# Order of the U/V building stages (make, high, middle, low part) inside each slot of the first attention chunk, on VectorE and ScalarE

A Trainium2 kernel in raw Bass, reviewed for correctness before it was run.

## The reference

~~~python
import numpy as np
import jax
import jax.numpy as jnp
def _softmax(x, axis=-1):
    return jax.nn.softmax(x, axis=axis)
def _gelu(x):
    return jax.nn.gelu(x, approximate=True)
def _silu(x):
    return jax.nn.silu(x)
def _sigmoid(x):
    return jax.nn.sigmoid(x)
def _layernorm(x, axis=-1, eps=1e-05):
    m = jnp.mean(x, axis=axis, keepdims=True)
    v = jnp.var(x, axis=axis, keepdims=True)
    return (x - m) / jnp.sqrt(v + eps)
def _scatter_add(tgt, idx, src, axis=0):
    return tgt.at[idx].add(src)
def _segment_sum(src, seg, n):
    return jax.ops.segment_sum(src, seg, n)
kernel_name = 'mk_adj_ffn_d1_adj_r2_3ee162'
def setup_inputs(seed: int=0):
    np.random.seed(seed)
    _w = jnp.asarray
    def _rec_inputs():
        import jax
        import jax.numpy as jnp
        _gk = jax.random.key(seed)
        x = -0.0002928 + 1 * jax.random.normal(jax.random.fold_in(_gk, 1), (2048, 512), jnp.float32)
        _w = (1.0 + jnp.arange(2048, dtype=jnp.float32)) ** (-0.5)
        _w = _w / _w.mean()
        _pij = jnp.clip(0.00390625 * _w[:, None] * _w[None, :], 0.0, 1.0)
        _a = jax.random.uniform(jax.random.fold_in(_gk, 2), (2048, 2048)) < _pij
        _af = _a.astype(jnp.float32)
        adj = _af
        return (x, adj)
    x, adj = _rec_inputs()
    def _L0_gnn_setup():
        import jax, jax.numpy as jnp
        import numpy as np
        N = 2048
        D_IN = 512
        H = 16
        DH = D_IN // H
        ALPHA = 0.2
        MASK_VAL = -65500.0
        key = jax.random.key(seed)
        ks = jax.random.split(key, 7)
        x = jax.random.normal(ks[0], (N, D_IN), dtype=jnp.float32)
        adj = jax.random.randint(ks[1], (N, N), 0, 2).astype(jnp.float32)
        s = 1.0 / np.sqrt(D_IN)
        W_seq = jax.random.normal(ks[2], (D_IN, D_IN), dtype=jnp.float32) * s
        a1 = jax.random.normal(ks[3], (DH,), dtype=jnp.float32) / np.sqrt(DH)
        a2 = jax.random.normal(ks[4], (DH,), dtype=jnp.float32) / np.sqrt(DH)
        W_out = jax.random.normal(ks[5], (D_IN, D_IN), dtype=jnp.float32) * s
        b_out = jax.random.normal(ks[6], (D_IN,), dtype=jnp.float32) * 0.01
        return {'x': x, 'adj': adj, 'W_seq': W_seq, 'a1': a1, 'a2': a2, 'W_out': W_out, 'b_out': b_out}
    _L0_gnn_all = _L0_gnn_setup()
    _L0_gnn_in = {k: v for k, v in _L0_gnn_all.items() if k in ('W_seq', 'a1', 'a2', 'W_out', 'b_out')}
    del _L0_gnn_all
    def _L0_ffn_setup():
        import jax, jax.numpy as jnp
        import numpy as np
        B, S, D = (4, 1024, 512)
        E, H, K = (8, 1024, 2)
        key = jax.random.key(seed)
        k_x, k_g, k1, k2, k3 = jax.random.split(key, 5)
        x = jax.random.normal(k_x, (B, S, D), dtype=jnp.float32)
        Wg = jax.random.normal(k_g, (E, D), dtype=jnp.float32) * 0.02
        W1 = jax.random.normal(k1, (E, H, D), dtype=jnp.float32) * 0.02
        W2 = jax.random.normal(k2, (E, H, D), dtype=jnp.float32) * 0.02
        W3 = jax.random.normal(k3, (E, D, H), dtype=jnp.float32) * 0.02
        return {'x': x, 'Wg': Wg, 'W1': W1, 'W2': W2, 'W3': W3}
    _L0_ffn_all = _L0_ffn_setup()
    _L0_ffn_in = {k: v for k, v in _L0_ffn_all.items() if k in ('Wg', 'W1', 'W2', 'W3')}
    del _L0_ffn_all
    return {'x': x, 'adj': adj, 'L0_gnn_W_seq': _L0_gnn_in['W_seq'], 'L0_gnn_a1': _L0_gnn_in['a1'], 'L0_gnn_a2': _L0_gnn_in['a2'], 'L0_gnn_W_out': _L0_gnn_in['W_out'], 'L0_gnn_b_out': _L0_gnn_in['b_out'], 'L0_ffn_Wg': _L0_ffn_in['Wg'], 'L0_ffn_W1': _L0_ffn_in['W1'], 'L0_ffn_W2': _L0_ffn_in['W2'], 'L0_ffn_W3': _L0_ffn_in['W3']}
def reference(x, adj, L0_gnn_W_seq, L0_gnn_a1, L0_gnn_a2, L0_gnn_W_out, L0_gnn_b_out, L0_ffn_Wg, L0_ffn_W1, L0_ffn_W2, L0_ffn_W3):
    import jax
    import jax.numpy as jnp
    def _L0_gnn_ref(x, adj, W_seq, a1, a2, W_out, b_out):
        import jax, jax.numpy as jnp
        import numpy as np
        N = 2048
        D_IN = 512
        H = 16
        DH = D_IN // H
        ALPHA = 0.2
        MASK_VAL = -65500.0
        seq = (x @ W_seq).reshape(N, H, DH)
        score1 = jnp.einsum('nhd,d->hn', seq, a1)
        score2 = jnp.einsum('nhd,d->hn', seq, a2)
        scores = score1[:, :, None] + score2[:, None, :]
        scores = jax.nn.leaky_relu(scores, negative_slope=ALPHA)
        scores = scores + (1.0 - adj)[None, :, :] * MASK_VAL
        attn = jax.nn.softmax(scores, axis=-1)
        hidden = jnp.einsum('hij,jhd->ihd', attn, seq).reshape(N, D_IN)
        hidden = hidden @ W_out + b_out
        return jax.nn.elu(hidden)
    def _L0_ffn_ref(x, Wg, W1, W2, W3):
        import jax, jax.numpy as jnp
        import numpy as np
        B, S, D = (4, 1024, 512)
        E, H, K = (8, 1024, 2)
        scores = jnp.einsum('bsd,ed->bse', x, Wg)
        topk_scores, topk_idx = jax.lax.top_k(scores, K)
        topk_probs = jax.nn.softmax(topk_scores, axis=-1)
        gating = jnp.sum(jax.nn.one_hot(topk_idx, E, dtype=x.dtype) * topk_probs[..., None], axis=-2)
        h1 = jnp.einsum('bsd,ehd->bseh', x, W1)
        h2 = jnp.einsum('bsd,ehd->bseh', x, W2)
        hidden = jax.nn.silu(h1) * h2
        expert_out = jnp.einsum('bseh,edh->bsed', hidden, W3)
        y = jnp.einsum('bse,bsed->bsd', gating, expert_out)
        return y
    x = x + _L0_gnn_ref(_layernorm(x, axis=-1), adj, L0_gnn_W_seq, L0_gnn_a1, L0_gnn_a2, L0_gnn_W_out, L0_gnn_b_out)
    x = x + _L0_ffn_ref(_layernorm(x, axis=-1)[None], L0_ffn_Wg, L0_ffn_W1, L0_ffn_W2, L0_ffn_W3)[0]
    return x
_drawn_inputs = setup_inputs
def setup_inputs(seed=0):
    import zlib
    import numpy as np
    out = dict(_drawn_inputs(seed))
    spreads = {}
    factors = {'L0_gnn_b_out': 6.431}
    for name, (base, spread) in spreads.items():
        noise = np.random.default_rng([zlib.crc32(name.encode()), seed]).standard_normal(out[name].shape)
        drawn = base * np.exp(spread * noise) if base else spread * noise
        out[name] = jnp.asarray(drawn.astype(out[name].dtype))
    for name, factor in factors.items():
        out[name] = (out[name] * factor).astype(out[name].dtype)
    return out
~~~

## The kernel before

This version deadlocked:

~~~text
DeadlockException: Deadlock detected!
simulate(): machine quiescent with 11 timeline(s) still parked — deadlock:
  core 0 I-243: parked on SemWait { wait: SyncWait { sync_type: semaphore, id: 138, ant_name: Some("uv_ready"), wait_mode: sem_ge_imm, wait_value: Some(3), wait_reg: None }, receive_overhead_ns: 11 }
  core 0 I-2738: parked on SemWait { wait: SyncWait { sync_type: semaphore, id: 142, ant_name: Some("mask_ready"), wait_mode: sem_ge_imm, wait_value: Some(4), wait_reg: None }, receive_overhead_ns: 0 }
  core 0 I-3183: parked on SemWait { wait: SyncWait { sync_type: semaphore, id: 149, ant_name: Some("adj_ok"), wait_mode: sem_ge_imm, wait_value: Some(8), wait_reg: None }, receive_overhead_ns: 8 }
  core 0 I-3329: parked on SemWait { wait: SyncWait { sync_type: semaphore, id: 134, ant_name: Some("seq_used"), wait_mode: sem_ge_imm, wait_value: Some(5), wait_reg: None }, receive_overhead_ns: 8 }
  core 0 I-3331: parked on DeviceAcquire { device: Engine { engine: Activation, component: WAIT_STAGE }, role: OTHER, parts: DeviceParts { mask: 65535, mode: 0 } }
  core 0 I-3334: parked on DeviceAcquire { device: Engine { engine: Activation, component: WAIT_STAGE }, role: OTHER, parts: DeviceParts { mask: 65535, mode: 0 } }
  core 0 I-4879: parked on DeviceAcquire { device: Engine { engine: PE, component: WAIT_STAGE }, role: OTHER, parts: DeviceParts { mask: 65535, mode: 0 } }
[cut]
~~~

Parts that the change does not touch are left out, as marked.

~~~python
import concourse.bass as bass
from concourse import mybir
from contextlib import ExitStack
F32 = mybir.dt.float32
F32R = mybir.dt.float32r
F8 = mybir.dt.float8e5
U8 = mybir.dt.uint8
BF16 = mybir.dt.bfloat16
I32 = mybir.dt.int32
ALU = mybir.AluOpType
ACT = mybir.ActivationFunctionType
AX = mybir.AxisListType
P = 128
N, D = 2048, 512
H, DH = 16, 32
E, HID = 8, 1024
KT = D // P
NT = N // P
CH = 512
NC = N // CH
TPC = CH // P
Q = DH + 1
Q2 = 2 * Q
PARTS = 3
EPS = 1e-5
BIG = float(2 ** 60)
HG = 4
NG = H // HG
UT = 4
UPG = NT // UT
BJ = 4
NB = NT // BJ
SLOTS = NB * H
RING = 8
ON_ACT = 3
ONE8 = 0x3C
AVS = 5
TILE_BYTES = 6 * D * 4
XT_REST = (KT * N + KT * D - TPC * D - KT * D - D) * 4 - TILE_BYTES
SETUP_AT = (TILE_BYTES + XT_REST + 2 * UT * HG * Q2 * 4 + 2 * NT * H * 4 + 2 * NT * CH
            + NT * H * PARTS * Q2 * 2 + 4 * NT * H * 4)
UN = E * HID // P
GH = 2
GPE = HID // P // GH
GROUPS = UN // GH
WU = 2 * KT * P + D
def build(nc, x, adjT, W_seq, a1, a2, W_out, b_out, WgT, ffn_w, out):
    ctx = ExitStack()
    with ctx:
        def keep(name, shape, dt, where=None):
            return (where or ctx).enter_context(nc.sbuf_tensor(name, shape, dt))
        def sem(name):
            return ctx.enter_context(nc.semaphore(name))
        s1_rows = nc.dram_tensor("s1_rows", [NC * H, CH], F32, kind="Internal").ap()
        x2_dram = nc.dram_tensor("x2_dram", [NT - TPC, P, D], F32, kind="Internal").ap()
        xh_dram = nc.dram_tensor("xh_dram", [NC - 1, P, KT, CH], F32, kind="Internal").ap()
        xl_dram = nc.dram_tensor("xl_dram", [NC - 1, P, KT, CH], F32, kind="Internal").ap()
# ... lines 58 to 65 left out
        bank = [ctx.enter_context(nc.psum_tensor(f"bank{i}", [P, 512], F32)) for i in range(8)]
# ... lines 67 to 80 left out
        A = ExitStack()
# ... lines 82 to 125 left out
        B = ctx
# ... lines 127 to 139 left out
        XH = [keep(f"XH{c}", [P, KT, CH], F32R, B) for c in range(NC)]
        XL = [keep(f"XL{c}", [P, KT, CH], F32R, B) for c in range(NC)]
# ... lines 142 to 227 left out
        Z_ALL, X_ALL, N_ALL, C_ALL = 2, 5, 4, 6
        TR, PR = bank[6], bank[7]
        C_LAST, T_LAST = NC - 1, NT - TPC
        HIDDEN_DONE = C_ALL * NG * NC
        LAST_VAR = 4 * TPC + 1
        V32 = lambda ap: ap.bitcast(I32)
        TAKE = {NB * h + NB - 1 + 6: h for h in range(H)}
        AV_DONE = [-(-NT * (p + 1) // AVS) - 1 for p in range(NT)]
        TAKE_AV = {t + 6: p for p, t in enumerate(AV_DONE)}
        COMBINE = {NB * HG * (g + 1) - 1 + 7: g for g in range(NG)}
        TR1 = {8: 0, 9: 1, 16: 2, 17: 3}
        HIDT = {14: 0, 15: 1, 22: 2, 23: 3}
        PROJ = {24 + 8 * k: k for k in range(TPC)}
        TOK_Z = {30 + 8 * k: k for k in range(TPC)}
        TOK_EXP = {31 + 8 * k: k for k in range(TPC)}
        TOK_X = {32 + 8 * k: k for k in range(TPC)}
        TOK_N = {34 + 8 * k: k for k in range(TPC)}
        TR2 = {35 + 8 * k: k for k in range(TPC)}
        TOK_HL = {min(41 + 8 * k, SLOTS - 1): k for k in range(TPC)}
        DEGREES = 58
        MAKE_AT = {n: (NT // AVS) * (n - UPG) + (n - UPG) * (NT % AVS) // AVS + 2 for n in range(UPG, UPG * NG)}
        SEQ = {at - 6: n for n, at in MAKE_AT.items()}
        MAKE_AT.update({UPG - 2: 0, UPG - 1: 1})
        MAKE = {at: n for n, at in MAKE_AT.items()}
        HI = REST = {at + 1: n for n, at in MAKE_AT.items()}
        MID = LOW = {at + 2: n for n, at in MAKE_AT.items()}
# ... lines 254 to 260 left out
        GATE_EXP = 13
        SU = [0]
# ... lines 263 to 333 left out
        def _(dve):
            dve.wait_ge(const_ok, 1)
            setup_vector(dve)
            def uv_make(n):
# ... lines 338 to 349 left out
                last.then_inc(seq_used, 1)
            def uv_rest(n, low):
                part = uv[:, unit(n)[0], unit(n)[1], :]
                k = 1 if low else 0
# ... lines 354 to 370 left out
                h, b = n // NB, n % NB
                dve.wait_ge(relu_ready, SLOTS * c + n + 1)
                for k in range(ON_ACT, BJ):
                    nc.vector.tensor_scalar(mask[:, n % RING, k, :].bitcast(U8), s1_bc[:, h % HG, :],
                                            s2_neg[:, BJ * b + k, h:h + 1], float(ONE8),
                                            ALU.is_gt, ALU.mult).then_inc(cmp_ready, 1)
                dve.wait_ge(cmp_ready, (BJ - ON_ACT) * (SLOTS * c + n + 1))
                m = V32(mask[:, n % RING])
                last = nc.vector.tensor_tensor(m, m, V32(adj[:, BJ * b:BJ * (b + 1), :]), ALU.bitwise_and)
                last.then_inc(mask_ready, 1)
            def take_sums(c, h):
                dve.wait_ge(batch_done, NB * (H * c + h + 1) + RING)
                for q in range(2):
                    last = nc.vector.tensor_reduce(
                        sums[:, 2 * q:2 * q + 2, h % HG, :],
                        bank[2 * (h % 2) + q][:, 0:2 * PARTS * Q2].rearrange("p (t r q) -> p t q r", t=2, r=PARTS),
                        axis=AX.X, op=ALU.add)
                last.then_inc(sums_free, 1)
            def take_av(c, p):
                g, t = p // TPC, p % TPC
                dve.wait_ge(av_ready, NT * c + p + 1)
                nc.vector.tensor_reduce(
                    av[:, g % 2, t],
                    bank[4 + p % 2][:, 0:HG * PARTS * Q].rearrange("p (h r q) -> p h q r", h=HG, r=PARTS),
                    axis=AX.X, op=ALU.add).then_inc(av_free, 1)
            def combine(c, g):
                n = C_ALL * (NG * c + g)
                a, u, v = av[:, g % 2], sums[:, :, :, 0:Q], sums[:, :, :, Q:Q2]
                ra, rc = (f[:, bass.ds(TPC * c, TPC), HG * g:HG * (g + 1)].unsqueeze(3).broadcast_to([P, TPC, HG, Q])
                          for f in (row_a, row_c))
                dve.wait_ge(sums_free, HG * (NG * c + g + 1) + 2)
                dve.sem_inc(held, 1)
                nc.vector.tensor_tensor(a, a, v, ALU.subtract).then_inc(comb, 1)
                nc.vector.tensor_tensor(u, u, ra, ALU.mult).then_inc(comb, 1)
                dve.wait_ge(comb, n + 1)
                nc.vector.tensor_tensor(a, a, rc, ALU.mult).then_inc(comb, 1)
                dve.wait_ge(comb, n + 3)
                nc.vector.tensor_tensor(a, a, u, ALU.add).then_inc(comb, 1)
                dve.wait_ge(comb, n + 4)
                nc.vector.reciprocal(rden[:], a[:, :, :, DH]).then_inc(comb, 1)
                dve.wait_ge(comb, n + 5)
                dve.wait_ge(tok_tr1, TPC * c + 1)
                nc.vector.tensor_tensor(hid[:, :, D // NG * g:D // NG * (g + 1)].rearrange("p t (h d) -> p t h d", d=DH),
                                        a[:, :, :, 0:DH], rden[:].unsqueeze(3).broadcast_to([P, TPC, HG, DH]),
                                        ALU.mult).then_inc(comb, 1)
            def token_z(T):
                dve.wait_ge(tok_proj, T + 1)
                nc.vector.tensor_tensor(z[:], PR[:], b_row[:], ALU.add).then_inc(tok_z, 1)
                dve.wait_ge(tok_z, Z_ALL * T + 1)
                nc.vector.tensor_scalar(ez[:], z[:], 0.0, None, ALU.min).then_inc(tok_z, 1)
            def token_x(T):
                n = X_ALL * T
                dve.wait_ge(tok_exp, T + 1)
                nc.vector.scalar_tensor_tensor(ez[:], z[:], 0.0, ez[:], ALU.max, ALU.add).then_inc(tok_x, 1)
                dve.wait_ge(tok_x, n + 1)
                dve.wait_ge(xt_in, 16 * (T + 1))
                nc.vector.scalar_tensor_tensor(xt[:], ez[:], -1.0, xt[:], ALU.add, ALU.add).then_inc(tok_x, 1)
                dve.wait_ge(tok_x, n + 2)
                nc.vector.bn_stats(bst[:], xt[:]).then_inc(tok_x, 1)
                dve.wait_ge(tok_x, n + 3)
                dve.sem_inc(held, 1)
                nc.vector.bn_aggr(mv[:], bst[:]).then_inc(tok_x, 1)
                dve.wait_ge(tok_x, n + 4)
                nc.vector.tensor_scalar(rs[:, 0:1], mv[:, 1:2], EPS, None, ALU.add).then_inc(tok_x, 1)
            def token_norm(T):
                n = N_ALL * T
                dve.wait_ge(tok_rs, T + 1)
                nc.vector.scalar_tensor_tensor(rs[:, 2:3], rs[:, 1:2], rs[:, 1:2], rs[:, 0:1],
                                               ALU.mult, ALU.mult).then_inc(tok_n, 1)
                dve.wait_ge(tok_n, n + 1)
                nc.vector.tensor_scalar(rs[:, 2:3], rs[:, 2:3], -0.5, 1.5, ALU.mult, ALU.add).then_inc(tok_n, 1)
                dve.wait_ge(tok_n, n + 2)
                nc.vector.tensor_tensor(rs[:, 3:4], rs[:, 1:2], rs[:, 2:3], ALU.mult).then_inc(tok_n, 1)
                dve.wait_ge(tok_n, n + 3)
                nc.vector.tensor_scalar(xn[:], xt[:], mv[:, 0:1], rs[:, 3:4], ALU.subtract, ALU.mult).then_inc(tok_n, 1)
            def token_low(T):
                dve.wait_ge(tok_xh, T + 1)
                nc.vector.tensor_tensor(xl[:], TR[:].rearrange("p (k i) -> p k i", k=KT), xh[:].bitcast(F32),
                                        ALU.subtract).then_inc(tok_low, 1)
            def chunk(c):
                first = isinstance(c, int)
                T = TPC * (c - 1)
                fix_adj(c)
                for n in range(SLOTS):
                    masks(c, n)
                    if n + SLOTS in TAKE and not first:
                        take_sums(c - 1, TAKE[n + SLOTS])
                    if n in TAKE:
                        take_sums(c, TAKE[n])
                    if n in TAKE_AV:
                        take_av(c, TAKE_AV[n])
                    if n + SLOTS in COMBINE and not first:
                        combine(c - 1, COMBINE[n + SLOTS])
                    if n in COMBINE:
                        combine(c, COMBINE[n])
                    if not first:
                        if n in TOK_Z:
                            token_z(T + TOK_Z[n])
                        if n in TOK_X:
                            token_x(T + TOK_X[n])
                        if n in TOK_N:
                            token_norm(T + TOK_N[n])
                        if n in TOK_HL:
                            token_low(T + TOK_HL[n])
                    else:
                        if n in MAKE:
                            uv_make(MAKE[n])
                        if n in REST:
                            uv_rest(REST[n], False)
                        if n in LOW:
                            uv_rest(LOW[n], True)
            uv_make(0)
            uv_make(1)
            for low in (False, True):
                for n in range(2):
                    uv_rest(n, low)
            chunk(0)
            with dve.Fori(1, NC) as c:
                chunk(c)
            for h in (H - 2, H - 1):
                take_sums(NC - 1, h)
            combine(NC - 1, NG - 1)
            def split_lo(u, s, par):
                dve.wait_ge(w_hi_ok, u + 1)
                nc.vector.tensor_tensor(w_lo[par][:, s, :], w_raw[:, s, :], w_hi[par][:, s, :].bitcast(F32),
                                        ALU.subtract).then_inc(w_lo_ok, 1)
            def make_gates():
                G = [0]
                def gstep(ins):
                    ins.then_inc(gate_dve, 1)
                    G[0] += 1
                    dve.wait_ge(gate_dve, G[0])
                b8 = lambda r: top[:, r, :].unsqueeze(2).broadcast_to([P, NT, E])
                dve.wait_ge(const_ok, 1 + E)
                rk = rank[:].unsqueeze(1).broadcast_to([P, NT, E])
                dve.wait_ge(sc_ready, 1)
                gstep(nc.vector.tensor_copy(sc[:], bank[7][:, 0:NT * E].rearrange("p (t e) -> p t e", e=E)))
                gstep(nc.vector.tensor_reduce(top[:, 0, :], sc[:], axis=AX.X, op=ALU.max))
                for r, eq in ((0, eq1), (1, eq2)):
                    gstep(nc.vector.tensor_tensor(eq[:], sc[:], b8(r), ALU.is_equal))
                    gstep(nc.vector.tensor_tensor(eq[:], eq[:], rk, ALU.mult))
                    gstep(nc.vector.tensor_reduce(top[:, 3, :], eq[:], axis=AX.X, op=ALU.max))
                    gstep(nc.vector.tensor_tensor(eq[:], eq[:], b8(3), ALU.is_equal))
                    if r == 0:
                        gstep(nc.vector.scalar_tensor_tensor(sc[:], eq[:], -3.0e38, sc[:], ALU.mult, ALU.add))
                        gstep(nc.vector.tensor_reduce(top[:, 1, :], sc[:], axis=AX.X, op=ALU.max))
                gstep(nc.vector.tensor_tensor(top[:, 2, :], top[:, 1, :], top[:, 0, :], ALU.subtract))
                assert G[0] == GATE_EXP, G[0]
                dve.wait_ge(gate_exp, 1)
                gstep(nc.vector.tensor_scalar(top[:, 4, :], top[:, 2, :], 1.0, None, ALU.add))
                gstep(nc.vector.reciprocal(top[:, 4, :], top[:, 4, :]))
                gstep(nc.vector.tensor_tensor(top[:, 5, :], top[:, 2, :], top[:, 4, :], ALU.mult))
                gstep(nc.vector.tensor_tensor(eq1[:], eq1[:], b8(4), ALU.mult))
                gstep(nc.vector.tensor_tensor(eq2[:], eq2[:], b8(5), ALU.mult))
                gstep(nc.vector.tensor_tensor(gates[:], eq1[:], eq2[:], ALU.add))
                dve.wait_ge(acc_in, 16)
            def last_z_min(k):
                dve.wait_ge(last_proj, k + 1)
                nc.vector.tensor_tensor(z4[:, k, :], bank[4 + k][:], b_row[:], ALU.add).then_inc(last_z, 1)
                dve.wait_ge(last_z, 2 * k + 1)
                nc.vector.tensor_scalar(ez4[:, k, :], z4[:, k, :], 0.0, None, ALU.min).then_inc(last_z, 1)
            def last_x2(k):
                x2 = acc[:, T_LAST + k, :]
                dve.wait_ge(last_exp, k + 1)
                nc.vector.scalar_tensor_tensor(ez4[:, k, :], z4[:, k, :], 0.0, ez4[:, k, :],
                                               ALU.max, ALU.add).then_inc(last_x, 1)
                dve.wait_ge(last_x, 4 * k + 1)
                dve.wait_ge(last_in, 16)
                nc.vector.scalar_tensor_tensor(x2, ez4[:, k, :], -1.0, x2, ALU.add, ALU.add).then_inc(last_x, 1)
                dve.wait_ge(last_x, 4 * k + 2)
                nc.vector.bn_stats(bst4[:, k, :], x2).then_inc(last_x, 1)
                dve.wait_ge(last_x, 4 * k + 3)
                nc.vector.bn_aggr(mv4[:, k, :], bst4[:, k, :]).then_inc(last_x, 1)
            def last_norm():
                dve.wait_ge(last_x, 4 * TPC)
                nc.vector.tensor_scalar(rs4[:, 0, :], mv4[:, :, 1], EPS, None, ALU.add).then_inc(last_x, 1)
                dve.wait_ge(last_rs, 1)
                y, t = rs4[:, 1, :], rs4[:, 2, :]
                nc.vector.tensor_tensor(t, y, y, ALU.mult).then_inc(last_n, 1)
                dve.wait_ge(last_n, 1)
                nc.vector.scalar_tensor_tensor(t, t, -0.5, rs4[:, 0, :], ALU.mult, ALU.mult).then_inc(last_n, 1)
                dve.wait_ge(last_n, 2)
                nc.vector.scalar_tensor_tensor(rs4[:, 3, :], t, 1.5, y, ALU.add, ALU.mult).then_inc(last_n, 1)
                dve.wait_ge(last_n, 3)
                for k in range(TPC):
                    nc.vector.tensor_scalar(xn4[:, k, :], acc[:, T_LAST + k, :], mv4[:, k, 0:1], rs4[:, 3, k:k + 1],
                                            ALU.subtract, ALU.mult).then_inc(last_n, 1)
            def last_lows():
                for k in range(TPC):
                    dve.wait_ge(last_xh, k + 1)
                    o = slice(k * P, (k + 1) * P)
                    nc.vector.tensor_tensor(XL[C_LAST][:, :, o], bank[4 + k][:].rearrange("p (k i) -> p k i", k=KT),
                                            XH[C_LAST][:, :, o].bitcast(F32), ALU.subtract).then_inc(last_low, 1)
            def hidden(S, par):
                for ht in range(GH):
                    n = GH * S + ht
                    dve.wait_ge(silu_ready, n + 1)
                    dve.wait_ge(h2_ready, n + 1)
                    nc.vector.tensor_tensor(act_g[:, ht, :], act_s[:, ht, :], bank[2 * ht + 1][:],
                                            ALU.mult).then_inc(g_ready, 1)
                    dve.wait_ge(g_ready, n + 1 + GH)
                    dve.wait_ge(y_ready, TPC * (S + 1))
                    nc.vector.tensor_copy(h_hi[:, par, ht, :], act_g[:, ht, :]).then_inc(hi_done, 1)
                    dve.wait_ge(hi_done, n + 1)
                    nc.vector.tensor_tensor(h_lo[:, par, ht, :], act_g[:, ht, :], h_hi[:, par, ht, :].bitcast(F32),
                                            ALU.subtract).then_inc(hid_ready, 1)
            def take_y(S, c, e):
                for tt in range(TPC):
                    t = TPC * c + tt
                    dve.wait_ge(y_ready, TPC * S + tt + 1 + 2 * TPC)
                    nc.vector.scalar_tensor_tensor(acc[:, t, :], bank[4 + tt][:], gates[:, t, bass.ds(e, 1)],
                                                   acc[:, t, :], ALU.mult, ALU.add).then_inc(y_used, 1)
            for k in range(TPC):
                if k < GH:
                    split_lo(k, k, 0)
                last_z_min(k)
# ... lines 587 to 592 left out
            def two_groups(i, last):
                for k in range(2 * NC):
                    grp = 2 * i + k // NC
                    S = 2 * NC * i + k
# ... lines 597 to 601 left out
                    if k % NC < GH and not (last and k >= NC):
                        split_lo(GH * (grp + 1) + k % NC, k % NC, (k // NC + 1) % 2)
            two_groups(0, False)
            with dve.Fori(1, GROUPS // 2 - 1) as i:
                two_groups(i, False)
            two_groups(GROUPS // 2 - 1, True)
        @block.sync
        def _(sp):
# ... lines 610 to 643 left out
            def chunk(c):
                first = isinstance(c, int)
                T = TPC * (c - 1)
# ... lines 647 to 671 left out
            sp.wait_ge(comb, HIDDEN_DONE)
            sp.wait_ge(adj_in, 64 * (NC + 1))
            for i in range(HG):
                sp.wait_ge(s1_in[i], 16 * (NC * H // HG + 1))
            sp.dma_start(acc[:, T_LAST:, :], xv[:, T_LAST:, :]).then_inc(last_in, 16)
            for c in range(C_LAST):
                sp.dma_start(XH[c][:].bitcast(F32), xh_dram[c]).then_inc(XT_in[c], 16)
                sp.dma_start(XL[c][:].bitcast(F32), xl_dram[c]).then_inc(XT_in[c], 16)
            sp.dma_start(acc[:, 0:T_LAST, :], x2_dram.rearrange("t p d -> p t d")).then_inc(acc_in, 16)
            with sp.Fori(1, UN // 2) as i:
                for s in range(2):
                    sp.wait_ge(w_hi_ok, 2 * i + s - 1)
                    sp.wait_ge(w_lo_ok, 2 * i + s - 1)
                    sp.sem_inc(held, 1)
                    sp.dma_start(w_raw[:, s, :], ffn_w[2 * i + s]).then_inc(raw_in[s], 16)
            ov = out.rearrange("(t p) d -> p t d", p=P)
            for c in range(NC):
                sp.wait_ge(y_used, TPC * NC * (GROUPS - 1) + TPC * (c + 1) + 4)
                sp.dma_start(ov[:, TPC * c:TPC * (c + 1), :], acc[:, TPC * c:TPC * (c + 1), :]).then_inc(out_done, 16)
            sp.wait_ge(out_done, 16 * NC)
        @block.gpsimd
        def _(pool):
            adj_v = adjT.rearrange("(j p) i -> p j i", p=P)
            def load_adj(c):
                for q in range(4):
                    pool.dma_start(adj_next[:, 4 * q:4 * q + 4, :],
                                   adj_v[:, 4 * q:4 * q + 4, c * CH:(c + 1) * CH]).then_inc(adj_in, 16)
            nc.gpsimd.memset(ident[:], 0.0).then_inc(su_pool, 1)
            nc.gpsimd.memset(ones[:], 1.0).then_inc(su_pool, 1)
            nc.gpsimd.memset(ones_bf[:], 1.0).then_inc(su_pool, 1)
            nc.gpsimd.memset(minus_half[:], -0.5).then_inc(su_pool, 1)
            pool.wait_ge(su_pool, 4)
            nc.gpsimd.affine_select(out=ident[:], in_=ident[:], compare_op=ALU.not_equal, fill=1.0, base=0,
                                    pattern=[[-1, P]], channel_multiplier=1).then_inc(const_ok, 1)
            for q in range(4):
                pool.wait_ge(su_dve, SU_VAR[q])
                nc.gpsimd.tensor_tensor(rs0[:, 1, 4 * q:4 * q + 4], rs0[:, 0, 4 * q:4 * q + 4],
                                        minus_half[:, 0:4], ALU.pow).then_inc(su_pool, 1)
                if q == 0:
                    load_adj(0)
            def rsqrt(T):
                pool.wait_ge(tok_x, X_ALL * (T + 1))
                nc.gpsimd.tensor_tensor(rs[:, 1:2], rs[:, 0:1], minus_half[:, 0:1], ALU.pow).then_inc(tok_rs, 1)
            for c in range(NC):
                pool.wait_ge(adj_ok, 4 * (c + 1))
                load_adj((c + 1) % NC)
                if c > 0:
                    with pool.Fori(TPC * (c - 1), TPC * c) as T:
                        rsqrt(T)
            pool.wait_ge(last_x, LAST_VAR)
            nc.gpsimd.tensor_tensor(rs4[:, 1, :], rs4[:, 0, :], minus_half[:], ALU.pow).then_inc(last_rs, 1)
            for e in range(E):
                nc.gpsimd.memset(rank[:, e:e + 1], float(E - e)).then_inc(const_ok, 1)
        @block.scalar
        def _(act):
            for t in range(NT):
                act.wait_ge(su_tr, t + 1)
                nc.scalar.copy(xT[:, :, t * P:(t + 1) * P],
                               bank[t % 2][:].rearrange("p (k i) -> p k i", k=KT)).then_inc(su_xT, 1)
                if t % TPC == TPC - 1:
                    c = t // TPC
                    act.wait_ge(su_sT, c + 1)
                    nc.scalar.copy(s21T[:, c * CH:(c + 1) * CH], bank[4 + c % 2][0:2 * H, :]).then_inc(su_sTc, 1)
            act.wait_ge(su_dve, SU_COLS[0])
            nc.scalar.activation(col_B[:], s2c[:], ACT.Exp).then_inc(su_act, 1)
            nc.scalar.activation(col_D[:], s2c[:], ACT.Exp, scale=0.2).then_inc(su_act, 1)
            nc.scalar.activation(row_a[:], ylo[:], ACT.Exp, scale=0.8).then_inc(su_act, 1)
            nc.scalar.activation(row_c[:], y_col[:], ACT.Exp, scale=-0.8).then_inc(su_act, 1)
            def uv_part(n, k):
                act.wait_ge(rest_ready if k else seq_used, n + 1)
                nc.scalar.copy(uv[:, unit(n)[0], unit(n)[1], k * Q2:(k + 1) * Q2],
                               uvf[:, n % 2]).then_inc(mid_ready if k else hi_ready, 1)
            def relus(c, n):
                h, b = n // NB, n % NB
                if b == 0:
                    act.wait_ge(s1_in[h % HG], 16 * (NG * c + h // HG + 1))
                act.wait_ge(batch_done, SLOTS * c + n + 1)
                act.sem_inc(held, 1)
                for k in range(ON_ACT):
                    last = nc.scalar.activation(mask[:, n % RING, k, :], s1_bc[:, h % HG, :], ACT.Relu, scale=BIG,
                                                bias=s2_big[:, BJ * b + k, h:h + 1], saturate=False)
                last.then_inc(relu_ready, 1)
            def hidT_copy(T, k):
                act.wait_ge(tok_tr1, T + 2)
                nc.scalar.copy(hidT[:, k], (TR, PR)[k % 2][:].rearrange("p (k i) -> p k i", k=KT)).then_inc(tok_hidT, 1)
            def elu_exp(T):
                act.wait_ge(tok_z, Z_ALL * (T + 1))
                nc.scalar.activation(ez[:], ez[:], ACT.Exp).then_inc(tok_exp, 1)
            def xh_copy(T):
                act.wait_ge(tok_tr2, T + 1)
                act.wait_ge(xhl_out, 32 * T + 16)
                nc.scalar.copy(xh[:], TR[:].rearrange("p (k i) -> p k i", k=KT)).then_inc(tok_xh, 1)
            def chunk(c):
                first = isinstance(c, int)
                T = TPC * (c - 1)
                for n in range(SLOTS):
                    relus(c, n)
                    if not first:
                        if n in HIDT:
                            hidT_copy(T + HIDT[n], HIDT[n])
                        if n in TOK_EXP:
                            elu_exp(T + TOK_EXP[n])
                        if n in TOK_HL:
                            xh_copy(T + TOK_HL[n])
                    else:
                        if n in HI:
                            uv_part(HI[n], 0)
                        if n in MID:
                            uv_part(MID[n], 1)
            for k in range(2):
                for n in range(2):
                    uv_part(n, k)
            chunk(0)
            with act.Fori(1, NC) as c:
                chunk(c)
            def split_hi(grp, s, par):
                act.wait_ge(raw_in[s], 16 * (grp + 1))
                if not isinstance(grp, int) or grp > 0:
                    act.wait_ge(y_ready, TPC * NC * (grp - 1) + 2 * TPC)
                nc.scalar.copy(w_hi[par][:, s, :], w_raw[:, s, :]).then_inc(w_hi_ok, 1)
            def silu(S):
                for ht in range(GH):
                    n = GH * S + ht
                    act.wait_ge(h1_ready, n + 1)
                    act.wait_ge(g_ready, n + 1)
                    nc.scalar.activation(act_s[:, ht, :], bank[2 * ht][:], ACT.Silu).then_inc(silu_ready, 1)
            for k in range(TPC):
                act.wait_ge(last_tr1, k + 1)
                nc.scalar.copy(hidT[:, k], bank[4 + k][:].rearrange("p (k i) -> p k i", k=KT)).then_inc(last_hidT, 1)
            for i in range(HG):
                act.wait_ge(s1_in[i], 16 * (NC * H // HG + 1))
            for u in range(GH):
                split_hi(0, u, 0)
            for k in range(TPC):
                act.wait_ge(last_z, 2 * (k + 1))
                nc.scalar.activation(ez4[:, k, :], ez4[:, k, :], ACT.Exp).then_inc(last_exp, 1)
            def keep_scores(c):
                act.wait_ge(row_ready, c + 1)
                nc.scalar.copy(scT[:, c * CH:(c + 1) * CH], bank[4 + c % 2][0:E, :]).then_inc(row_kept, 1)
            silu(0)
            for c in range(2):
                keep_scores(c)
            for k in range(TPC):
                act.wait_ge(last_tr2, k + 1)
                nc.scalar.copy(XH[C_LAST][:, :, k * P:(k + 1) * P],
                               bank[4 + k][:].rearrange("p (k i) -> p k i", k=KT)).then_inc(last_xh, 1)
            def two_groups(i, last):
                for k in range(2 * NC):
                    grp = 2 * i + k // NC
                    S = 2 * NC * i + k
                    if not (last and k == 2 * NC - 1):
                        silu(S + 1)
                    if isinstance(i, int) and S == 0:
                        for c in range(2, NC):
                            keep_scores(c)
                        act.wait_ge(gate_dve, GATE_EXP)
                        nc.scalar.activation(top[:, 2, :], top[:, 2, :], ACT.Exp).then_inc(gate_exp, 1)
                    if k % NC < GH and not (last and k >= NC):
                        split_hi(grp + 1, k % NC, (k // NC + 1) % 2)
            two_groups(0, False)
            with act.Fori(1, GROUPS // 2 - 1) as i:
                two_groups(i, False)
            two_groups(GROUPS // 2 - 1, True)
        @block.tensor
        def _(pe):
            mm = nc.tensor.matmul
            pe.sem_inc(batch_done, RING)
            pe.sem_inc(sums_free, 2)
            pe.sem_inc(av_free, 2)
            pe.sem_inc(tok_tr1, 1)
            pe.sem_inc(g_ready, GH)
            pe.sem_inc(y_ready, 2 * TPC)
            pe.sem_inc(y_used, TPC)
            pe.wait_ge(const_ok, 1)
            def project_seq(n):
                g, q = n // UPG, n % UPG
                if g > 0:
                    pe.wait_ge(seq_used, n - 1)
                for i in range(UT):
                    t = UT * q + i
                    for k in range(KT):
                        last = mm(seq_bank(n)[:, i * P:(i + 1) * P], xT[:, k, t * P:(t + 1) * P],
                                  w_seq[:, k, g * P:(g + 1) * P], start=(k == 0), stop=(k == KT - 1))
                last.then_inc(seq_ready, 1)
            def score_rows(c):
                pe.wait_ge(su_dve, SU_W12[0])
                if c >= 2:
                    pe.wait_ge(su_sTc, c - 1)
                for k in range(KT):
                    last = mm(bank[4 + c % 2][0:2 * H, :], w12[:, k, :], xT[:, k, c * CH:(c + 1) * CH],
                              start=(k == 0), stop=(k == KT - 1))
                last.then_inc(su_sT, 1)
            pe.wait_ge(w_in, 64)
            for t in range(NT):
                pe.wait_ge(su_dve, SU_XN[t])
                if t >= 2:
                    pe.wait_ge(su_xT, t - 1)
                for k in range(KT):
                    last = nc.tensor.transpose(bank[t % 2][:, k * P:(k + 1) * P], xall[:, t, k * P:(k + 1) * P], ident[:])
                last.then_inc(su_tr, 1)
                if t % TPC == TPC - 1:
                    c = t // TPC
                    pe.wait_ge(su_xT, t + 1)
                    if c == 0:
                        project_seq(c)
                    score_rows(c)
                    if 0 < c < NC - 1:
                        project_seq(c)
            pe.wait_ge(su_sTc, NC)
            for t in range(NT):
                last = nc.tensor.transpose(bank[0][:, t * 2 * H:(t + 1) * 2 * H], s21T[:, t * P:(t + 1) * P],
                                           ident[0:2 * H, 0:2 * H])
            last.then_inc(su_cols, 1)
            project_seq(UPG - 1)
            pe.wait_ge(su_dve, SU_DIAG[0])
            mm(bank[1][:, 0:H], ones[0:H, :], gdiag[:], start=True, stop=True).then_inc(su_g, 1)
            def degrees(c):
                pe.wait_ge(adj_in, 64 * (c + 1))
# ... lines 890 to 893 left out
            def head_batch(c, n):
# ... lines 895 to 899 left out
                for k in range(BJ):
                    j = BJ * b + k
                    for t in range(TPC):
                        o = (t % 2) * PARTS * Q2
                        last = mm(bank[2 * (h % 2) + t // 2][:, o:o + PARTS * Q2],
                                  mask[:, n % RING, k, t * P:(t + 1) * P], uv[:, j, h, :],
                                  start=(j == 0 and t % 2 == 0), stop=(j == NT - 1), skip_group_check=True)
                last.then_inc(batch_done, 1)
            def adj_v(c, n):
# ... lines 909 to 940 left out
            def chunk(c):
                first = isinstance(c, int)
                T = TPC * (c - 1)
# ... lines 944 to 983 left out
            def three(out_, hi, lo, rhi, rlo, start, stop):
                mm(out_, hi, rhi, start=start, stop=False)
                mm(out_, hi, rlo, start=False, stop=False)
                return mm(out_, lo, rhi, start=False, stop=stop)
            def up(S, grp, par, c):
                if c == 0:
# ... lines 990 to 1050 left out
            def two_groups(i, last):
                for k in range(2 * NC):
                    grp = 2 * i + k // NC
                    S = 2 * NC * i + k
# ... lines 1055 to 1061 left out
                    down(S, grp, (k // NC) % 2, k % 2, k % NC)
            two_groups(0, False)
            with pe.Fori(1, GROUPS // 2 - 1) as i:
                two_groups(i, False)
            two_groups(GROUPS // 2 - 1, True)
def kernel(**inputs):
    import numpy as np
# ... lines 1069 to 1079 left out
    arrays = {k: np.ascontiguousarray(v) for k, v in arrays.items()}
    nc = bacc.Bacc("TRN2", target_bir_lowering=False, num_devices=1, dynamic_dma_scratch_size=4096)
    args = [nc.dram_tensor(k, v.shape, mybir.dt.from_np(v.dtype), kind="ExternalInput").ap() for k, v in arrays.items()]
    args.append(nc.dram_tensor("out", (N, D), F32, kind="ExternalOutput").ap())
# ... lines 1084 to 1087 left out
~~~

## The change

From unit 2 on, each unit of the U/V operand goes through a pipeline spread over the slots of chunk 0: VectorE makes it in fp32, ScalarE and VectorE peel off the high and middle bf16 parts, and VectorE writes the low part. Units share the two-deep scratch `uvf[:, n % 2]`, so a make must follow the low part of the unit two before it. The change runs the stages of one slot oldest unit first: low, rest, make on VectorE, and middle, high on ScalarE. The slot tables and every semaphore count stay as they were.

~~~diff
--- before.py
+++ after.py
@@ -472,14 +472,14 @@
                             token_norm(T + TOK_N[n])
                         if n in TOK_HL:
                             token_low(T + TOK_HL[n])
                     else:
+                        if n in LOW:
+                            uv_rest(LOW[n], True)
+                        if n in REST:
+                            uv_rest(REST[n], False)
                         if n in MAKE:
                             uv_make(MAKE[n])
-                        if n in REST:
-                            uv_rest(REST[n], False)
-                        if n in LOW:
-                            uv_rest(LOW[n], True)
             uv_make(0)
             uv_make(1)
             for low in (False, True):
                 for n in range(2):
@@ -773,12 +773,12 @@
                             elu_exp(T + TOK_EXP[n])
                         if n in TOK_HL:
                             xh_copy(T + TOK_HL[n])
                     else:
+                        if n in MID:
+                            uv_part(MID[n], 1)
                         if n in HI:
                             uv_part(HI[n], 0)
-                        if n in MID:
-                            uv_part(MID[n], 1)
             for k in range(2):
                 for n in range(2):
                     uv_part(n, k)
             chunk(0)
~~~

## The check

The check is the build for the chip, then a run in the instruction-level simulator with its race detector on. The run must end, and the outputs must be finite and agree with the reference within bounds. The ways it can end:

A. it passes
B. a data race: two accesses to the same memory (SBUF, PSUM or DRAM) that nothing orders, a PSUM bank conflict among them
C. a semaphore race: a wait that different increments can meet, or an increment or clear that is not ordered with a wait and can change what the wait sees
D. deadlock or hang: instructions wait on each other for ever, whether the build finds the cycle, the simulator stops, or the run times out
E. NaN or inf turns up in an output or on the way
F. wrong values: finite, but they differ from the reference by more than the check allows
G. a read of memory that was never written or still holds another tile's data, or an access out of bounds
H. the build refuses the kernel: no space, an operand or instruction that the hardware rules do not allow, or a check of the builder such as low-precision accumulation
I. the chip stops the program with an error

## The review, before the run

**What stopped the earlier version.** With `NT // AVS = 3` and `NT % AVS = 1`, `MAKE_AT` for units 4 to 15 is 2, 5, 8, 11, 14, 18, 21, 24, 27, 30, 34, 37. The update adds units 2 and 3 at slots 0 and 1. Slot 2 therefore holds MAKE 4, REST 3 and LOW 2.

`uvf[:, n % 2]` is shared by units 2 and 4. The trace shows a wait on `uv_ready >= 3`, which fits `uv_make(4)` waiting for LOW 2. In the old order LOW 2 came later on the same in-order engine. ScalarE stood at slot 3 on `seq_used >= 5`, which is HI 4, and this agrees.

**New order, slot by slot.**
- Prelude: units 0 and 1 finish, so `seq_used` = 2 and `uv_ready` = 2.
- Slot 0: VectorE runs MAKE 2, so `seq_used` = 3.
- Slot 1: ScalarE HI 2 needs `seq_used` 3. VectorE then runs REST 2, and MAKE 3 finds `uv_ready` 2 and gives `seq_used` 4.
- Slot 2: ScalarE MID 2 needs `rest_ready` 3 from slot 1, and HI 3 needs `seq_used` 4. VectorE runs LOW 2 (`uv_ready` = 3), REST 3 and MAKE 4, which now finds its 3.
- Slot 3: ScalarE MID 3 needs `rest_ready` 4, and HI 4 needs `seq_used` 5. Both came from VectorE slot 2. VectorE runs LOW 3 and REST 4.
- Slot 4: MID 4 and LOW 4.
- From slot 5 the makes are at least three slots apart, so no slot holds two stages and the new order changes nothing there.

Each slot's `relus` and `masks` come before these stages on their engines, so the mask handshake adds no back edge. No cycle remains between the two engines.

**TensorE.** `project_seq(n)` waits for `seq_used >= n - 1`. Unit 6 at slot 2 needs MAKE 4, and unit 7 at slot 5 needs MAKE 5. Neither make needs the PE slot that waits for it.

`SEQ` has keys -4 and -1 for units 4 and 5, which must be issued in code not shown. They need `seq_used` 3 and 4. The old run reached both: ScalarE had passed HI 3, which waits for 4.

The mask ring lets VectorE run eight slots ahead, while `take_sums` and `take_av` lag six. The attention product takes five pieces a slot, so it needs unit 2 at slot 1 and unit 3 at slot 2. Their low parts come at VectorE slots 2 and 3, which need no batch from those PE slots. Later groups start at PE slots 12, 25 and 38, and each unit's LOW falls within reach.

**Races on the scratch.** ScalarE reads `uvf` for HI after `seq_used` and for MID after `rest_ready`. The next make follows `uv_ready`, which follows `mid_ready`. As the Trainium skill's "VectorE: DVE Perf Modes" says, program order on VectorE is not a data fence, but these chains pass through semaphores. Each semaphore has one incrementing engine, and units still arrive in ascending order. `uv` is written once per unit and not reused for another unit.

**Unchanged.** Counts for `relu_ready`, `cmp_ready` and `mask_ready` stay at one per slot, and `SLOTS * c + n + 1` matches. Shapes, dtypes and the arithmetic of the split are untouched. The loop `Fori(1, NC)` skips the edited branch because `first` is false there. The wait in SP on `mask_ready` 4 is released at slot 3.

**Least trust.** The least trusted place is the handover around chunk 0 on TensorE, whose text is partly missing. Units 2 and 3 now stay in PSUM until slots 0 and 1, while `degrees(0)` must run before `fix_adj(0)`. If `degrees(0)` uses a bank that holds unit 2 or 3 without a wait, values would be lost.

The old trace shows only that this does not block. It does not show that the banks are disjoint. Waits on `uv_ready` inside `adj_v` are likewise assumed, though the later units could not work without them. Code after chunk 0 was not reached by the old run.

Chances: A 70%, B 8%, C 2%, D 9%, E 1%, F 6%, G 3%, H 1%, I 0%.

Forecast: A

## The result

The version passed the check.

## Why

**The knot in the earlier version.** `MAKE_AT` puts unit 4 at slot 2, and the update puts units 2 and 3 at slots 0 and 1. `REST` is one slot after a make, and `LOW` two. Slot 2 of chunk 0 thus holds MAKE 4, REST 3 and LOW 2 on VectorE.

In the old code, `uv_make` stood first in the slot, `uv_rest(..., False)` second and `uv_rest(..., True)` third. The waiter, MAKE 4, came before the holder, LOW 2, on the same in-order engine. MAKE 4 needs LOW 2 because both units use the same half of `uvf[:, n % 2]`.

The tool text fits: one timeline was parked on `uv_ready` with wait value 3, and units 0 and 1 had brought the count to 2. Another was parked on `seq_used` with 5. That fits `uv_part(4, 0)`, ScalarE's HI 4 at slot 3, which waits for MAKE 4. `project_seq(6)` on TensorE waits for the same value, but the parked id, I-3329, stands just before I-3331 and I-3334, which are parked on the Activation wait stage. The wait inside `uv_make` and the increment of `uv_ready` are in lines left out, so their place is inferred from these values.

**Why the new order ends.** In slot 2, VectorE now runs LOW 2, REST 3, MAKE 4.
- LOW 2 needs MID 2, which ScalarE runs in slot 2 after `rest_ready` 3 from VectorE's slot 1.
- REST 3 needs HI 3, also in ScalarE's slot 2, after `seq_used` 4 from VectorE's slot 1.
- MAKE 4 then finds `uv_ready` 3.

In slot 3, ScalarE's MID 3 and HI 4 depend on VectorE's slot 2, and VectorE's LOW 3 and REST 4 depend on them. From unit 4 on, makes are at least three slots apart, so from slot 5 no slot holds two stages.

**The scratch.** HI reads after `last.then_inc(seq_used, 1)`, and MID reads after `rest_ready`. The next make of the same half follows the low part of the older unit. Units still arrive in ascending order on each engine, so `n + 1` still names the right unit. The values are unaffected, since each unit goes through the same operations.

**TensorE.** `pe.sem_inc(batch_done, RING)` gives ScalarE eight slots before it needs a batch, and no `take_sums` or `take_av` falls before slot 9. VectorE therefore needs no finished batch to reach slots 2 and 3, where units 2 and 3 become ready for TensorE. The passing run confirms that the left-out lines, among them those issuing units 4 and 5, fit this order.

**Slips that would break it.**
- With `MID` and `LOW` at `at + 3`, LOW 2 would fall at slot 3, after MAKE 4 at slot 2. No order inside a slot could then help (not run).
- Swapping only the ScalarE lines would leave MAKE 4 before LOW 2 and the same deadlock (not run).

**What is not settled.** By the count, VectorE's swap alone would end the deadlock: with the old ScalarE order, HI 3 and MID 2 both still complete in slot 2. No run separates the two halves. The pass shows no race in the banks used by `degrees`, but their assignment is not visible.

## On a chip

No chip run is shown. The make, rest and low order rests on in-order engines and semaphores in the code rather than on timing, but the PSUM use in the lines left out cannot be judged by reading. The Trainium skill's "PSUM — Partial Sum Buffer" says two engines in one bank and quadrant at once raise an error and mostly corrupt colliding reads, so those banks are the point to watch.

## The review in hindsight

The forecast was right. The deciding step was the slot table: "Slot 2 therefore holds MAKE 4, REST 3 and LOW 2", tied to the parked values `uv_ready` 3 and `seq_used` 5, followed by a walk of slots 0 to 4 with the counts that many of the stages need. The remark that makes from slot 5 on are at least three slots apart closed the rest of the chunk.

Checking that VectorE can reach slots 2 and 3 without a batch from TensorE closed a second possible cycle. The doubt about `degrees` was fairly marked as resting on missing text, and the run found no fault there.

One gap is real though harmless: the two halves of the edit were not weighed apart. Walking the old ScalarE order beside the new VectorE order would have shown that VectorE's swap carries the repair. The review named the shared slot but did not say how tight the tables are: slot 2 is the last slot in which LOW 2 can still come before MAKE 4, so only the order inside it avoids the deadlock.

## What to carry to other kernels

When a software pipeline is spread over slots by tables, list every slot that holds stages of several units, and check that the stage freeing a buffer stands before the stage reusing it on the same engine. Running the oldest unit first does this when release and reuse fall in one slot; it cannot help when the release falls in a later slot. The units placed by hand at the start deserve their own count, since here the regular spacing was safe and only the early units collided. Parked wait values in a deadlock report help to name the unit: match them to the expression in each wait (`n + 1` in `uv_part`, `n - 1` in `project_seq`), and use the instruction ids to tell which engine is parked.
